# A change to a kernel

A Trainium2 kernel in Tile. Each change is traced through the code before it is run; then its result is given, and at the end why.

## The inputs

From the reference program:

~~~python
kernel_name = 'mk_macaron_d1_jaxref_r8_a7ddfe'
_drawn_inputs = setup_inputs
def setup_inputs(seed: int=0):
    np.random.seed(seed)
    _w = jnp.asarray
    def _L0_attn_setup():
        import jax, jax.numpy as jnp
        import numpy as np
        H = 32
        DN = 128
        DR = 64
        DV = 128
        DQ = DN + DR
        HID = 512
        NEG_INF = -1e+30
        key = jax.random.key(seed)
        k0, k1, k2, k3 = jax.random.split(key, 4)
        B, S = (4, 128)
        hidden_states = jax.random.normal(k0, (B, S, HID), dtype=jnp.float32)
        wq = jax.random.normal(k1, (HID, H * DQ), dtype=jnp.float32) * 0.02
        wkv = jax.random.normal(k2, (HID, H * (DN + DV) + DR), dtype=jnp.float32) * 0.02
        wo = jax.random.normal(k3, (H * DV, HID), dtype=jnp.float32) * 0.02
        return {'hidden_states': hidden_states, 'wq': wq, 'wkv': wkv, 'wo': wo}
    _L0_attn_in = _L0_attn_setup()
    def _L0_ffn_setup():
        import jax, jax.numpy as jnp
        import numpy as np
        BATCH, SEQ, D = (2, 256, 512)
        K, TOPK, RANK = (64, 16, 16)
        ALPHA = 32.0
        SCALING = ALPHA / RANK
        key = jax.random.key(seed)
        k1, k2, k3, k4 = jax.random.split(key, 4)
        x = jax.random.normal(k1, (BATCH, SEQ, D), dtype=jnp.float32)
        A = jax.random.normal(k2, (K, RANK, D), dtype=jnp.float32) * 0.02
        B = jax.random.normal(k3, (K, D, RANK), dtype=jnp.float32) * 0.02
        Wr = jax.random.normal(k4, (K, D), dtype=jnp.float32) * 0.02
        return {'x': x, 'A': A, 'B': B, 'Wr': Wr}
    _L0_ffn_in = _L0_ffn_setup()
    _d = {'L0_attn_hidden_states': _L0_attn_in['hidden_states'], 'L0_attn_wq': _L0_attn_in['wq'], 'L0_attn_wkv': _L0_attn_in['wkv'], 'L0_attn_wo': _L0_attn_in['wo'], 'L0_ffn_A': _L0_ffn_in['A'], 'L0_ffn_B': _L0_ffn_in['B'], 'L0_ffn_Wr': _L0_ffn_in['Wr']}
    _x0 = _d['L0_attn_hidden_states']
    _d['L0_attn_hidden_states'] = jax.random.normal(jax.random.fold_in(jax.random.key(seed), 1), (4, 256, 512), dtype=_x0.dtype)
    del _x0
    return _d
def setup_inputs(seed=0):
    import zlib
    import numpy as np
    out = dict(_drawn_inputs(seed))
    spreads = {}
    factors = {'L0_attn_wq': 4.189, 'L0_ffn_A': 2.73, 'L0_ffn_Wr': 2.896}
    for name, (base, spread) in spreads.items():
        noise = np.random.default_rng([zlib.crc32(name.encode()), seed]).standard_normal(out[name].shape)
        drawn = base * np.exp(spread * noise) if base else spread * noise
        out[name] = jnp.asarray(drawn.astype(out[name].dtype))
    for name, factor in factors.items():
        out[name] = (out[name] * factor).astype(out[name].dtype)
    return out
~~~

## The kernel

This version passes the check below.

~~~python
from contextlib import ExitStack
import concourse.bass as bass
import concourse.tile as tile
from concourse import mybir
from concourse._compat import with_exitstack
from concourse.masks import make_identity
F32 = mybir.dt.float32
AF = mybir.ActivationFunctionType
ALU = mybir.AluOpType
AX = mybir.AxisListType
P = 128
B, S, D = 4, 256, 512
N = B * S
NT = N // P
DC = D // P
H, DN, DR, DV = 32, 128, 64, 128
DQ = DN + DR
HG = 2
NG = H // HG
E, R = 64, 16
KR = E * R
KC = KR // P
SCALE = DQ ** -0.5
EPS = 1e-5
MASKED = -1e30
TAKEN = -3e38
@with_exitstack
def macaron_kernel(
    ctx: ExitStack,
    tc: tile.TileContext,
    x_in: bass.AP,
    wq: bass.AP,
    wkv: bass.AP,
    wo: bass.AP,
    a_t: bass.AP,
    b_t: bass.AP,
    wr_t: bass.AP,
    out: bass.AP,
):
    nc = tc.nc
    const = ctx.enter_context(tc.tile_pool(name="const", bufs=1))
    small = ctx.enter_context(tc.tile_pool(name="small", bufs=4))
    xscope = ctx.enter_context(ExitStack())
    xpool = xscope.enter_context(tc.tile_pool(name="xop", bufs=1))
    vpool = xscope.enter_context(tc.tile_pool(name="wv", bufs=1))
    ps_mm = ctx.enter_context(tc.tile_pool(name="ps_mm", bufs=5, space=bass.MemoryType.PSUM))
    ps_s = ctx.enter_context(tc.tile_pool(name="ps_s", bufs=1, space=bass.MemoryType.PSUM))
    ps_t = ctx.enter_context(tc.tile_pool(name="ps_t", bufs=2, space=bass.MemoryType.PSUM))
    x = const.tile([P, NT, D], F32, tag="x", name="x")
    def load_x(ts):
        for t in ts:
            nc.sync.dma_start(x[:, t, :], x_in[t * P : (t + 1) * P, :])
    load_x((0, 1))
    wr_sb = const.tile([P, DC, E], F32, tag="wr", name="wr_sb")
    nc.sync.dma_start(wr_sb, wr_t.rearrange("(c p) e -> p c e", p=P))
    ident = const.tile([P, P], F32, tag="ident", name="ident")
    make_identity(nc, ident)
    eps = const.tile([P, 1], F32, tag="eps", name="eps")
    nc.gpsimd.memset(eps, EPS)
    warm = const.tile([P, 1], F32, tag="warm", name="warm")
    nc.scalar.activation(warm, eps, AF.Sqrt)
    zeros = const.tile([P, P], F32, tag="zeros", name="zeros")
    nc.vector.memset(zeros, 0.0)
    idle = ps_s.tile([P, 512], F32, tag="s", name="idle")
    for _ in range(14):
        nc.tensor.matmul(idle[:, 0:P], lhsT=zeros, rhs=zeros, start=True, stop=True)
    mask = const.tile([P, 3, P], F32, tag="mask", name="mask")
    nc.gpsimd.memset(mask, 0.0)
    for blk in (0, 2):
        nc.gpsimd.affine_select(
            out=mask[:, blk, :],
            in_=mask[:, blk, :],
            compare_op=ALU.is_ge,
            fill=MASKED,
            base=0,
            pattern=[[-1, P]],
            channel_multiplier=1,
        )
    mask_f = mask.rearrange("p b k -> p (b k)")
    def norm_stats(ts, name):
        n = len(ts)
        mv = small.tile([P, n, 2], F32, tag="mv", name=f"mv_{name}")
        for j, t in enumerate(ts):
            st = small.tile([P, nc.vector.BN_STATS_DIM], F32, tag="st", name=f"st_{name}_{t}")
            tc.keep_in_program_order(nc.vector.bn_stats(out=st, in_=x[:, t, :]))
            nc.vector.bn_aggr(out=mv[:, j, :], in_=st)
        std = small.tile([P, n], F32, tag="std", name=f"std_{name}")
        nc.scalar.activation(std, mv[:, :, 1], AF.Sqrt, bias=eps)
        minus = small.tile([P, n], F32, tag="minus", name=f"minus_{name}")
        nc.scalar.mul(minus, mv[:, :, 0], -1.0)
        rstd = small.tile([P, n], F32, tag="rstd", name=f"rstd_{name}")
        nc.vector.reciprocal(rstd, std)
        bias = small.tile([P, n], F32, tag="bias", name=f"bias_{name}")
        for j in range(n):
            nc.scalar.mul(bias[:, j : j + 1], minus[:, j : j + 1], rstd[:, j : j + 1])
        return [(rstd[:, j : j + 1], bias[:, j : j + 1]) for j in range(n)]
    def normed(pool, ts, name):
        made = []
        for t, (rstd, bias) in zip(ts, norm_stats(ts, f"{name}_{ts[0]}")):
            xn = pool.tile([P, D], F32, tag="xn", name=f"xn_{name}_{t}")
            nc.scalar.activation(xn, x[:, t, :], AF.Identity, bias=bias, scale=rstd)
            made.append(xn)
        return made
    def transposed(xn, dst, name):
        pt = ps_t.tile([P, DC, P], F32, tag="pt", name=f"ptx_{name}")
        for c in range(DC):
            nc.tensor.transpose(pt[:, c, :], xn[:, c * P : (c + 1) * P], ident)
        nc.scalar.copy(dst, pt if dst.ndim == 3 else pt.rearrange("p (o c) k -> p o c k", o=2))
        return pt
    STEPS = (
        ("M1", 0, True, (0,)),
        ("M2", 2, True, (5,)),
        ("M6", 0, False, (2,)),
        ("M5", 1, True, (1,)),
        ("M7", 0, False, (4,)),
        ("M3", 1, False, (3,)),
        ("M4", 0, False, (6,)),
    )
    STEPS_LATE = (
        ("M1", 0, True, (0,)),
        ("M2", 2, True, (5,)),
        ("M3", 3, True, (2,)),
        ("M5", 1, True, (3, 7)),
        ("M6", 0, False, (3,)),
        ("M7", 0, False, (4,)),
        ("M4", 0, False, (6,)),
    )
    READS = (
        (0, 0, 0), (1, 1, 0), (0, 1, 0), (0, 1, 1), (1, 1, 1), (0, 0, 1), (1, 0, 0), (1, 1, 2)
    )
    LAST = (3, 4, 5, 6)
    def left_sums(eng, s, a11, a12, a21, a22, *of):
        s3 = s[3] if len(s) > 3 else a21
        r11, r12, r21, r22 = of or (a11, a12, a21, a22)
        eng.tensor_tensor(s[0], r21, r22, ALU.add)
        eng.tensor_tensor(s[1], s[0], r11, ALU.subtract)
        eng.tensor_tensor(s[2], r12, s[1], ALU.subtract)
        eng.tensor_tensor(s3, r11, r21, ALU.subtract)
        return {"M1": a11, "M2": a12, "M3": s[2], "M4": a22, "M5": s[0], "M6": s[1], "M7": s3}
    def right_sums(eng, t, b11, b12, b21, b22, late=None):
        late = late or eng
        eng.tensor_tensor(b12, b12, b11, ALU.subtract)
        eng.tensor_tensor(t[0], b22, b12, ALU.subtract)
        late.tensor_tensor(t[1], t[0], b11, ALU.subtract)
        late.tensor_tensor(t[2], b21, t[0], ALU.subtract)
        return {"M1": b11, "M2": b21, "M3": b22, "M4": t[2], "M5": b12, "M6": t[0], "M7": t[1]}
    def seven(product, read, name, steps=STEPS):
        banks = {}
        for m, b, first, reads in steps:
            if first:
                banks[b] = ps_mm.tile([P, 512], F32, tag="mm", name=f"{name}_{b}")
            product(m, banks[b], first)
            for r in reads:
                read(r, banks[b])
            yield
    def take(steps, n):
        for _ in range(n):
            next(steps, None)
    def load_experts(scope, name, side, eng, between=None):
        pool = scope.enter_context(
            tc.tile_pool(name=f"{name}_w", bufs=1, side=side, reuse_waits="tile")
        )
        b_sb = pool.tile([P, KC, D], F32, tag="b", name=f"b_{name}")
        bt = pool.tile([P, 3, 4, 256], F32, tag="bt", name=f"bt_{name}")
        a_sb = pool.tile([P, DC, KR], F32, tag="a", name=f"a_{name}")
        at = pool.tile([P, 3, 2, 512], F32, tag="at", name=f"at_{name}")
        a_v = a_t.rearrange("(c p) k -> p c k", p=P)
        b_v = b_t.rearrange("(c p) d -> p c d", p=P)
        def a_block(k, n):
            return slice(2 * k, 2 * k + 2), slice(512 * n, 512 * n + 512)
        def b_block(k, n):
            return slice(4 * k, 4 * k + 4), slice(256 * n, 256 * n + 256)
        for kn in ((0, 0), (1, 0), (1, 1), (0, 1)):
            c, e = a_block(*kn)
            nc.sync.dma_start(a_sb[:, c, e], a_v[:, c, e])
        if between is not None:
            between()
        for k in range(2):
            c = slice(4 * k, 4 * k + 4)
            nc.sync.dma_start(b_sb[:, c, :], b_v[:, c, :])
        every = [(k, n) for k in range(2) for n in range(2)]
        a_of = [a_sb[(slice(None), *a_block(*kn))] for kn in every]
        b_of = [b_sb[(slice(None), *b_block(*kn))] for kn in every]
        return (
            lambda: right_sums(eng, [at[:, i] for i in range(3)], *a_of, late=nc.gpsimd),
            lambda: right_sums(nc.gpsimd, [bt[:, i] for i in range(3)], *b_of),
        )
    def ffn(name, pairs, a_sums, b_sums, after, late):
        with ExitStack() as scope:
            work = scope.enter_context(
                tc.tile_pool(name=f"{name}_work", bufs=2, side="right", reuse_waits="tile")
            )
            def gates(n, ps):
                sc = work.tile([P, E], F32, tag="sc", name=f"sc_{n}")
                nc.vector.tensor_copy(sc, ps[:, 0:E])
                top = work.tile([P, 8], F32, tag="top", name=f"top_{n}")
                nc.vector.max(out=top, in_=sc)
                left = work.tile([P, E], F32, tag="left", name=f"left_{n}")
                nc.vector.match_replace(
                    out=left, in_to_replace=top, in_values=sc, imm_value=TAKEN
                )
                top2 = work.tile([P, 8], F32, tag="top2", name=f"top2_{n}")
                nc.vector.max(out=top2, in_=left)
                left2 = work.tile([P, E], F32, tag="left2", name=f"left2_{n}")
                nc.vector.match_replace(
                    out=left2, in_to_replace=top2, in_values=left, imm_value=TAKEN
                )
                nmax = work.tile([P, 1], F32, tag="nmax", name=f"nmax_{n}")
                nc.vector.tensor_scalar_mul(nmax, top[:, 0:1], -1.0)
                ex = ps[:, E : 2 * E]
                nc.scalar.activation(ex, sc, AF.Exp, bias=nmax)
                gate = work.tile([P, E], F32, tag="gate", name=f"gate_{n}", bufs=4)
                den = work.tile([P, 1], F32, tag="den", name=f"den_{n}")
                nc.vector.scalar_tensor_tensor(
                    gate, left2, TAKEN, ex, ALU.is_equal, ALU.mult, accum_out=den
                )
                rden = work.tile([P, 1], F32, tag="rden", name=f"rden_{n}")
                nc.vector.reciprocal(rden, den)
                nc.scalar.mul(gate, gate, rden)
                return gate
            def prepare(pair):
                n = f"{name}_{pair[0]}"
                tokens = normed(work, pair, name)
                yield
                xt = work.tile([P, 2, DC, P], F32, tag="fxT", name=f"fxT_{n}")
                pt = [transposed(tokens[i], xt[:, i], f"{name}_{t}") for i, t in enumerate(pair)]
                xs = work.tile([P, 4, 2, P], F32, tag="fxs", name=f"fxs_{n}")
                left = left_sums(
                    nc.vector,
                    [xs[:, i] for i in range(4)],
                    *(xt[:, i, k : k + 2] for i in range(2) for k in (0, 2)),
                    pt[0][:, 0:2],
                    pt[0][:, 2:4],
                    xt[:, 1, 0:2],
                    pt[1][:, 2:4],
                )
                lefts.append(left)
                yield
                gate = []
                for i, t in enumerate(pair):
                    ps = ps_mm.tile([P, 512], F32, tag="mm", name=f"pr_{name}_{t}")
                    for c in range(DC):
                        nc.tensor.matmul(
                            ps[:, :E],
                            lhsT=xt[:, i, c, :],
                            rhs=wr_sb[:, c, :],
                            start=(c == 0),
                            stop=(c == DC - 1),
                        )
                    gate.append(gates(f"{name}_{t}", ps))
                gated_by.append(gate)
            def hidden(pair, left, hgs):
                n = f"{name}_{pair[0]}"
                hg = hgs[pair] = work.tile([P, 2, KR], F32, tag="hg", name=f"hg_{n}")
                def product(m, ps, first):
                    for c in range(2):
                        nc.tensor.matmul(
                            ps,
                            lhsT=left[m][:, c, :],
                            rhs=a_right[m][:, c, :],
                            start=first and c == 0,
                            stop=c == 1,
                            skip_group_check=True,
                        )
                def read(r, ps):
                    i, j, adds = READS[r]
                    to = hg[:, i, j * 512 : (j + 1) * 512]
                    if adds == 1:
                        nc.vector.tensor_tensor(to, to, ps, ALU.add)
                    elif adds:
                        nc.vector.tensor_copy(to, ps)
                    else:
                        nc.scalar.copy(to, ps)
                steps = STEPS_LATE if late and pair == pairs[0] else STEPS
                yield from seven(product, read, f"ph_{n}", steps)
            def gated(hg, gate):
                ek = E // 2
                for j in range(2):
                    for i in range(2):
                        to = hg[:, i, j * 512 : (j + 1) * 512].rearrange("p (e r) -> p e r", r=R)
                        nc.gpsimd.tensor_tensor(
                            to,
                            to,
                            gate[i][:, j * ek : (j + 1) * ek].unsqueeze(2).to_broadcast([P, ek, R]),
                            ALU.mult,
                        )
            def turned(pair, hg):
                n = f"{name}_{pair[0]}"
                hgT = work.tile([P, 2, KC, P], F32, tag="hgT", name=f"hgT_{n}")
                hs = work.tile([P, 3, 4, P], F32, tag="hs", name=f"hs_{n}", bufs=1)
                s1, s2, s4 = (hs[:, i] for i in range(3))
                a11, a12, a21, a22 = (hgT[:, i, j : j + 4] for i in range(2) for j in (0, 4))
                for i, j in ((1, 0), (1, 1), (0, 0), (0, 1)):
                    pt = ps_t.tile([P, 4, P], F32, tag="pt", name=f"pth_{n}_{i}_{j}")
                    for c in range(4):
                        cc = j * 4 + c
                        nc.tensor.transpose(pt[:, c, :], hg[:, i, cc * P : (cc + 1) * P], ident)
                    nc.scalar.copy(hgT[:, i, j * 4 : j * 4 + 4, :], pt)
                    if (i, j) == (1, 1):
                        nc.vector.tensor_tensor(s1, a21, pt, ALU.add)
                    elif (i, j) == (0, 0):
                        nc.vector.tensor_tensor(s2, s1, pt, ALU.subtract)
                        nc.vector.tensor_tensor(a21, pt, a21, ALU.subtract)
                    elif (i, j) == (0, 1):
                        nc.vector.tensor_tensor(s4, pt, s2, ALU.subtract)
                return {
                    "M1": a11, "M2": a12, "M3": s4, "M4": a22, "M5": s1, "M6": s2, "M7": a21
                }
            def back(pair, left, b_right):
                n = f"{name}_{pair[0]}"
                def product(m, ps, first):
                    for c in range(4):
                        nc.tensor.matmul(
                            ps[:, 0:256],
                            lhsT=left[m][:, c, :],
                            rhs=b_right[m][:, c, :],
                            start=first and c == 0,
                            stop=c == 3,
                            skip_group_check=True,
                        )
                def read(r, ps):
                    i, j, _ = READS[r]
                    to = x[:, pair[i], j * 256 : (j + 1) * 256]
                    nc.vector.tensor_tensor(to, to, ps[:, 0:256], ALU.add)
                yield from seven(product, read, f"po_{n}")
            n = len(pairs)
            hgs, lefts, gated_by = {}, [], []
            tokens = prepare(pairs[0])
            take(tokens, 1)
            yield
            take(tokens, 2)
            a_right = a_sums()
            for u in range(n + 1):
                hid = hidden(pairs[u], lefts[u], hgs) if u < n else iter(())
                tokens = prepare(pairs[u + 1]) if u + 1 < n else iter(())
                take(hid, 1)
                take(tokens, 1)
                take(hid, 2)
                take(tokens, 1)
                take(hid, 1)
                take(tokens, 1)
                if 1 < u < n:
                    after(work, pairs[u - 2])
                if u > 0:
                    left = turned(pairs[u - 1], hgs[pairs[u - 1]])
                take(hid, 3)
                if u < n:
                    gated(hgs[pairs[u]], gated_by[u])
                if u == 0:
                    b_right = b_sums()
                if u > 0:
                    steps = back(pairs[u - 1], left, b_right)
                    take(steps, 4)
                    if u == n:
                        after(work, pairs[u - 2])
                    take(steps, 4)
            after(work, pairs[n - 1])
    wq_v = wq.rearrange("(c p) (h e) -> p c h e", p=P, e=DQ)
    wk_v = wkv[:, : H * DN].rearrange("(c p) (h e) -> p c h e", p=P, e=DN)
    wv_v = wkv[:, H * DN : H * (DN + DV)].rearrange("(c p) (h e) -> p c h e", p=P, e=DV)
    wo_v = wo.rearrange("(h p) d -> p h d", p=P)
    OUTER = {"M1": 0, "M2": 1, "M7": 2, "M4": 3, "M5": 4, "M6": 5, "M3": 6}
    INNER = {"M1": 0, "M2": 1, "M4": 3, "M5": 4, "M6": 5, "M3": 6, "M7": 7}
    xop = xpool.tile([P, 7, 8, S], F32, tag="xop", name="xop")
    def inner_sums(lo, hi):
        o = slice(lo, hi)
        left_sums(nc.vector, [xop[:, o, i] for i in range(4, 8)], *(xop[:, o, i] for i in range(4)))
    def norm_pair(work, pair):
        half, a = divmod(pair[0] // 2, 2)
        sl = slice(2 * a, 2 * a + 2)
        for i, xn in enumerate(normed(work, pair, "a")):
            dst = xop[:, 2 * half : 2 * half + 2, sl, i * P : (i + 1) * P]
            transposed(xn, dst, f"a_{pair[i]}")
        if half:
            left_sums(
                nc.vector, [xop[:, 4 + i, sl] for i in range(3)], *(xop[:, i, sl] for i in range(4))
            )
        elif a:
            inner_sums(0, 2)
    raw, rights, outs = {}, {}, {}
    def load(kind, p):
        if p >= NG:
            return
        pool = opool if kind == "o" else vpool
        w = pool.tile([P, HG, 512], F32, tag="w", name=f"w{kind}_{p}", bufs=2)
        if kind == "o":
            nc.sync.dma_start(w, wo_v[:, p * HG : (p + 1) * HG, :])
        else:
            for j in range(HG):
                nc.sync.dma_start(
                    w[:, j, :].rearrange("p (c e) -> p c e", c=DC), wv_v[:, :, p * HG + j]
                )
        raw[kind, p] = w
    def sums_of(kind, p):
        if p >= NG:
            return
        w = raw[kind, p]
        pool = opool if kind == "o" else vpool
        t = pool.tile([P, 3, 256], F32, tag="t", name=f"t{kind}_{p}", bufs=2 if kind == "o" else 1)
        if kind == "o":
            b = [w[:, k, n * 256 : (n + 1) * 256] for k in range(2) for n in range(2)]
        else:
            b = [w[:, n, k * 256 : (k + 1) * 256] for k in range(2) for n in range(2)]
        rights[kind, p] = right_sums(nc.gpsimd, [t[:, i, :] for i in range(3)], *b)
    def load_qk(p):
        if p >= NG:
            return
        w = {
            m: qkpool.tile([P, 7, P], F32, tag="w", name=f"wqk_{p}_{m}", bufs=8)
            for m in ("M1", "M5", "M2", "M6", "M7", "M3", "M4")
        }
        for m, k, n in (("M1", 0, 0), ("M5", 0, 1), ("M2", 1, 0), ("M3", 1, 1)):
            for i, view in enumerate((wq_v, wk_v)):
                nc.sync.dma_start(
                    w[m][:, i : i + 3 : 2], view[:, 2 * k : 2 * k + 2, p * HG + n, 0:DN]
                )
        right_sums(
            nc.gpsimd,
            [w[m][:, 0:4] for m in ("M6", "M7", "M4")],
            *(w[m][:, 0:4] for m in ("M1", "M5", "M2", "M3")),
        )
        rights["qk", p] = {
            m: right_sums(
                nc.gpsimd,
                [t[:, i] for i in range(4, 7)],
                *(t[:, i] for i in range(4)),
            )
            for m, t in w.items()
        }
    with ExitStack() as scope:
        experts = load_experts(
            scope, "f1", "right", nc.vector, lambda: load_x(range(2, NT))
        )
        load("v", 0)
        for _ in ffn(
            "f1", [(t, t + 1) for t in range(0, NT, 2)], *experts, after=norm_pair, late=True
        ):
            pass
    def right_pool(scope, name):
        return scope.enter_context(
            tc.tile_pool(name=name, bufs=2, side="right", reuse_waits="tile")
        )
    qkpool = right_pool(ctx, "wqk")
    hold = right_pool(ctx, "hold")
    opool = right_pool(ctx, "wo")
    attention = ExitStack()
    work = right_pool(attention, "work")
    pairs = right_pool(attention, "pairs")
    qks, vs, attns = {}, {}, {}
    BLOCK = ((0, 3), (1, 2))
    def chain(*parts):
        for part in parts:
            yield from part
    def make_qk(p):
        if p >= NG:
            return
        right = rights["qk", p]
        dst = qks[p] = pairs.tile([P, 4, 2, 512], F32, tag="qk", name=f"qk_{p}")
        def part(blocks, r):
            i, j, _ = READS[r]
            return dst[:, blocks, j, i * S : (i + 1) * S]
        def stage(ms, read, name):
            def product(n, ps, first):
                for i, m in enumerate(ms):
                    nc.tensor.matmul(
                        ps[:, i * S : (i + 1) * S],
                        lhsT=right[m][n],
                        rhs=xop[:, OUTER[m], INNER[n]],
                        start=first and i == 0,
                        stop=True,
                        skip_group_check=True,
                    )
            def read_all(r, ps):
                read(r, ps[:, 0 : len(ms) * S].rearrange("p (m s) -> p m s", s=S))
            yield from seven(product, read_all, f"pqk_{p}_{name}")
        def fresh(blocks):
            def read(r, ps):
                to = part(blocks, r)
                if READS[r][2]:
                    nc.vector.tensor_tensor(to, to, ps, ALU.add)
                else:
                    nc.scalar.copy(to, ps)
            return read
        def branch(blocks, into=None):
            def read(r, ps):
                to = part(blocks, r)
                of = to if READS[r][2] else part(slice(1, 2), r).to_broadcast(to.shape)
                nc.vector.tensor_tensor(to, of, ps, ALU.add)
                done(r, into)
            return read
        def onto(blocks, into=None):
            def read(r, ps):
                to = part(blocks, r)
                nc.vector.tensor_tensor(to, to, ps, ALU.add)
                done(r, into)
            return read
        def done(r, into):
            if into is not None and r in LAST:
                to, a, b = (part(slice(k, k + 1), r) for k in (into, 1, 2))
                nc.gpsimd.tensor_tensor(to, a, b, ALU.add)
        if p > 0:
            yield from stage(("M1", "M5"), fresh(slice(1, 3)), "a")
            yield from stage(("M2", "M6"), branch(slice(0, 2), 3), "b")
        else:
            nc.gpsimd.memset(dst[:, 2], 0.0)
            yield from stage(("M1",), fresh(slice(1, 2)), "m")
            yield from stage(("M2",), branch(slice(0, 1)), "n")
            yield from stage(("M6", "M5"), onto(slice(1, 3), 3), "a")
        yield from stage(("M7", "M3"), onto(slice(1, 4, 2), 2), "c")
        if p > 0:
            sums_of("v", p + 1)
        load_qk(p + 1)
        yield from stage(("M4",), onto(slice(1, 2)), "d")
    def make_v(p):
        if p >= NG:
            return
        right = rights["v", p]
        dst = vs[p] = pairs.tile([P, NT, HG, DV], F32, tag="v", name=f"v_{p}")
        def product(m, ps, first):
            for t in range(4):
                for c in range(2):
                    nc.tensor.matmul(
                        ps[:, t * P : (t + 1) * P],
                        lhsT=xop[:, OUTER[m], t // 2 * 2 + c, t % 2 * P : (t % 2 + 1) * P],
                        rhs=right[m][:, c * P : (c + 1) * P],
                        start=first and t == 0 and c == 0,
                        stop=c == 1,
                        skip_group_check=True,
                    )
        def read(r, ps):
            i, j, adds = READS[r]
            to = dst[:, i * 4 : (i + 1) * 4, j, :]
            of = ps.rearrange("p (t e) -> p t e", t=4)
            if adds:
                nc.vector.tensor_tensor(to, to, of, ALU.add)
            else:
                nc.scalar.copy(to, of)
        for i, _ in enumerate(seven(product, read, f"pv_{p}")):
            if i == 6 and p > 0:
                load("v", p + 1)
            yield
    def out_sums(p, engs):
        a = attns[p]
        s = hold.tile([P, 3, 512], F32, tag="so", name=f"so_{p}", bufs=1)
        n = 512 // len(engs)
        for k, eng in enumerate(engs):
            left_sums(
                eng,
                [s[:, i, k * n : (k + 1) * n] for i in range(3)],
                *(a[:, j, o + k * n : o + (k + 1) * n] for o in (0, 512) for j in range(2)),
            )
        outs[p] = {
            "M1": a[:, 0, 0:512],
            "M2": a[:, 1, 0:512],
            "M3": s[:, 2],
            "M4": a[:, 1, 512:1024],
            "M5": s[:, 0],
            "M6": s[:, 1],
            "M7": a[:, 0, 512:1024],
        }
    def project(p, u):
        right = rights["o", p]
        def product(m, ps, first):
            for tt in range(2):
                nc.tensor.matmul(
                    ps[:, tt * 256 : (tt + 1) * 256],
                    lhsT=outs[p][m][:, (2 * u + tt) * P : (2 * u + tt + 1) * P],
                    rhs=right[m],
                    start=first and tt == 0,
                    stop=True,
                    skip_group_check=True,
                )
        def read(r, ps):
            i, j, _ = READS[r]
            to = x[:, i * 4 + 2 * u : i * 4 + 2 * u + 2, j * 256 : (j + 1) * 256]
            nc.vector.tensor_tensor(to, to, ps.rearrange("p (t d) -> p t d", t=2), ALU.add)
        yield from seven(product, read, f"po_{p}_{u}")
    def probs(h, b):
        n = f"{h}_{b}"
        p, j = divmod(h, HG)
        half, a = divmod(b, 2)
        qT, kT = (qks[p][:, BLOCK[half][j], i, a * S : (a + 1) * S] for i in range(2))
        ps = ps_s.tile([P, 512], F32, tag="s", name=f"ps_{n}")
        nc.tensor.matmul(ps[:, 0:P], lhsT=qT[:, 0:P], rhs=kT[:, 0:P], start=True, stop=True)
        nc.tensor.matmul(ps[:, P : 3 * P], lhsT=qT[:, P : 2 * P], rhs=kT, start=True, stop=True)
        s = work.tile([P, 3 * P], F32, tag="s", name=f"s_{n}", bufs=3)
        least = small.tile([P, 2], F32, tag="least", name=f"least_{n}")
        den = small.tile([P, 2], F32, tag="aden", name=f"aden_{n}")
        rden = small.tile([P, 2], F32, tag="arden", name=f"arden_{n}")
        parts = (slice(0, P), slice(P, 3 * P))
        for i, cols in enumerate(parts):
            nc.vector.tensor_tensor_reduce(
                out=s[:, cols],
                in0=ps[:, cols],
                in1=mask_f[:, cols],
                scale=-SCALE,
                scalar=-TAKEN,
                op0=ALU.add,
                op1=ALU.min,
                accum_out=least[:, i : i + 1],
            )
        for i, cols in enumerate(parts):
            nc.scalar.activation(
                s[:, cols],
                s[:, cols],
                AF.Exp,
                bias=least[:, i : i + 1],
                scale=-1.0,
                accum_out=den[:, i : i + 1],
            )
        nc.vector.reciprocal(rden, den)
        for i, cols in enumerate(parts):
            nc.scalar.mul(s[:, cols], s[:, cols], rden[:, i : i + 1])
        return s
    def attend(h, b, pr):
        n = f"{h}_{b}"
        p, j = divmod(h, HG)
        if p not in attns:
            attns[p] = hold.tile([P, HG, N], F32, tag="attn", name=f"attn_{p}")
        pt = ps_t.tile([P, 4, P], F32, tag="pt", name=f"ptp_{n}")
        for blk in range(3):
            nc.tensor.transpose(pt[:, blk, :], pr[:, blk * P : (blk + 1) * P], ident)
        pT = work.tile([P, 3 * P], F32, tag="pT", name=f"pT_{n}")
        nc.scalar.copy(pT, pt[:, 0:3, :].rearrange("p b k -> p (b k)"))
        yield
        po = ps_t.tile([P, 512], F32, tag="pt", name=f"pa_{n}")
        nc.tensor.matmul(
            po[:, 0 : 2 * P],
            lhsT=vs[p][:, 2 * b, j, :],
            rhs=pT[:, 0 : 2 * P],
            start=True,
            stop=False,
        )
        nc.tensor.matmul(
            po[:, P : 2 * P],
            lhsT=vs[p][:, 2 * b + 1, j, :],
            rhs=pT[:, 2 * P : 3 * P],
            start=False,
            stop=True,
        )
        nc.scalar.copy(attns[p][:, j, b * S : (b + 1) * S], po[:, 0:S])
    sums_of("v", 0)
    load_qk(0)
    first_qk, first_v = make_qk(0), make_v(0)
    load("v", 1)
    take(first_v, 2)
    take(first_qk, 14)
    inner_sums(4, 6)
    take(first_v, 1)
    inner_sums(2, 4)
    inner_sums(6, 7)
    take(first_qk, 14)
    sums_of("v", 1)
    for k in (2, 2, 1, 1):
        take(first_qk, k)
        take(first_v, 1)
    take(first_qk, 12)
    UNITS = (
        "vvbvv",
        "vvbv",
        "qoqbqoq",
        "qoqbqoq",
        "qoqbqoq",
        "qoqbqoqoq",
        "qoqbqoqoq",
        "qoqqbqoqq",
    )
    LAST_UNITS = ("", "b", "oob", "oob", "oob", "oob", "ooob", "ooob")
    attending = []
    nothing = iter(())
    for p in range(NG):
        load("o", p)
        last = p == NG - 1
        streams = {"q": make_qk(p + 1), "v": make_v(p + 1), "o": nothing}
        for unit in range(HG * B):
            j, b = divmod(unit, B)
            h = p * HG + j
            streams["b"] = nothing
            if len(attending) > last:
                streams["b"] = attending.pop(0)
                take(streams["b"], 1)
            attending.append(attend(h, b, probs(h, b)))
            for k in (LAST_UNITS if last else UNITS)[unit]:
                take(streams[k], 1)
            if unit == last and p > 0:
                out_sums(p - 1, (nc.gpsimd,))
                streams["o"] = chain(*(project(p - 1, u) for u in range(2)))
            if unit == 0 and last:
                xscope.close()
                a_sums, b_sums = load_experts(ctx, "f2", "left", nc.gpsimd)
                a_right, b_right = a_sums(), b_sums()
                experts = (lambda: a_right), (lambda: b_right)
        for k in "qvo":
            take(streams[k], 100)
        sums_of("o", p)
    projecting = [project(NG - 1, u) for u in range(2)]
    outs[NG - 1] = {m: attns[NG - 1][:, j, 0:512] for j, m in enumerate(("M1", "M2"))}
    take(attending[0], 2)
    take(projecting[0], 2)
    take(attending[1], 2)
    take(projecting[1], 2)
    out_sums(NG - 1, (nc.vector, nc.gpsimd))
    attention.close()
    take(projecting[0], 7)
    def store(_, pair):
        for t in pair:
            for d in (slice(0, 256), slice(256, 512)):
                nc.sync.dma_start(out[t * P : (t + 1) * P, d], x[:, t, d])
    second_layer = ffn("f2", [(t, t + 4) for t in range(4)], *experts, after=store, late=False)
    next(second_layer)
    take(projecting[1], 7)
    for _ in second_layer:
        pass
def kernel(
    L0_attn_hidden_states,
    L0_attn_wq,
    L0_attn_wkv,
    L0_attn_wo,
    L0_ffn_A,
    L0_ffn_B,
    L0_ffn_Wr,
):
    import numpy as np
    import concourse.bacc as bacc
    from concourse.bass_utils import run_bass_kernel_spmd
    given = {
        "x": np.asarray(L0_attn_hidden_states).reshape(N, D),
        "wq": np.asarray(L0_attn_wq),
        "wkv": np.asarray(L0_attn_wkv),
        "wo": np.asarray(L0_attn_wo),
        "a_t": np.asarray(L0_ffn_A).reshape(KR, D).T,
        "b_t": np.asarray(L0_ffn_B).transpose(0, 2, 1).reshape(KR, D),
        "wr_t": np.asarray(L0_ffn_Wr).T,
    }
    nc = bacc.Bacc("TRN2", target_bir_lowering=False, num_devices=1)
    arrays, args = {}, []
    for name, a in given.items():
        a = np.ascontiguousarray(a)
        arrays[f"in_{name}"] = a
        args.append(
            nc.dram_tensor(f"in_{name}", a.shape, mybir.dt.from_np(a.dtype), kind="ExternalInput").ap()
        )
    args.append(nc.dram_tensor("out_x", (N, D), F32, kind="ExternalOutput").ap())
    with tile.TileContext(nc) as tc:
        macaron_kernel(tc, *args)
    r = run_bass_kernel_spmd(nc, [arrays], core_ids=[0])
    return r.results[0]["out_x"].reshape(B, S, D)
~~~

## The check

Each version is built for the chip and then run in the instruction-level simulator with its race detector on. The run must end, and the outputs must be finite and agree with the reference within bounds. A version can fail by a data race, a semaphore race, a deadlock, NaN or inf, wrong values, a read of memory that it has not written, or a refusal by the build. The simulator fills memory that was never written with NaN and refuses most reads of bytes that still belong to an earlier tile. Tile gives a tile its slot at its first write; tiles of one tag take their slots in the order in which the code first writes them, while other ready work may be reordered; a deadlock over slots is found when the kernel is built. The race detector takes semaphore waits and drains, with what follows from them, as order. Queue order serves between TensorE's matmuls and transposes, except in the row-tile case below; on another engine it does not order a compute instruction's write after an earlier compute instruction's read, whatever the distance. It also counts as data races, when nothing orders them, two engines on one PSUM bank and 32-partition quadrant, reads included; two matmuls from different row tiles of one tiling mode into one bank and quadrant; and two Pool instructions in which different Q7 cores both read or both write the same 16 partitions, the cores being counted from each operand's start partition. A wait on an engine's compute instruction covers its earlier compute instructions. Most reads of SBUF or PSUM bytes last written under another tensor's name are refused, padding included.

## Change 1, to the kernel above

~~~diff
--- before.py
+++ after.py
@@ -94,12 +94,10 @@
         for j in range(n):
             nc.scalar.mul(bias[:, j : j + 1], minus[:, j : j + 1], rstd[:, j : j + 1])
         return [(rstd[:, j : j + 1], bias[:, j : j + 1]) for j in range(n)]
-    def normed(pool, ts, name):
-        made = []
-        for t, (rstd, bias) in zip(ts, norm_stats(ts, f"{name}_{ts[0]}")):
-            xn = pool.tile([P, D], F32, tag="xn", name=f"xn_{name}_{t}")
+    def normed(pool, ts, name, made=None):
+        made = made or [pool.tile([P, D], F32, tag="xn", name=f"xn_{name}_{t}") for t in ts]
+        for t, xn, (rstd, bias) in zip(ts, made, norm_stats(ts, f"{name}_{ts[0]}")):
             nc.scalar.activation(xn, x[:, t, :], AF.Identity, bias=bias, scale=rstd)
-            made.append(xn)
         return made
     def transposed(xn, dst, name):
         pt = ps_t.tile([P, DC, P], F32, tag="pt", name=f"ptx_{name}")
@@ -333,14 +331,16 @@
             for u in range(n + 1):
                 hid = hidden(pairs[u], lefts[u], hgs) if u < n else iter(())
                 tokens = prepare(pairs[u + 1]) if u + 1 < n else iter(())
+                behind = after(work, pairs[u - 2]) if u > 1 else iter(())
                 take(hid, 1)
+                take(behind, 1)
                 take(tokens, 1)
                 take(hid, 2)
                 take(tokens, 1)
                 take(hid, 1)
                 take(tokens, 1)
-                if 1 < u < n:
-                    after(work, pairs[u - 2])
+                if u < n:
+                    take(behind, 1)
                 if u > 0:
                     left = turned(pairs[u - 1], hgs[pairs[u - 1]])
                 take(hid, 3)
@@ -350,11 +350,9 @@
                     b_right = b_sums()
                 if u > 0:
                     steps = back(pairs[u - 1], left, b_right)
-                    take(steps, 4)
-                    if u == n:
-                        after(work, pairs[u - 2])
-                    take(steps, 4)
-            after(work, pairs[n - 1])
+                    take(behind, 1)
+                    take(steps, 8)
+        yield from after(None, pairs[n - 1])
     wq_v = wq.rearrange("(c p) (h e) -> p c h e", p=P, e=DQ)
     wk_v = wkv[:, : H * DN].rearrange("(c p) (h e) -> p c h e", p=P, e=DN)
     wv_v = wkv[:, H * DN : H * (DN + DV)].rearrange("(c p) (h e) -> p c h e", p=P, e=DV)
@@ -368,7 +366,11 @@
     def norm_pair(work, pair):
         half, a = divmod(pair[0] // 2, 2)
         sl = slice(2 * a, 2 * a + 2)
-        for i, xn in enumerate(normed(work, pair, "a")):
+        last = pair[1] == NT - 1
+        where = [xop[:, 6, k : k + 2, :].rearrange("p a s -> p (a s)") for k in (4, 6)]
+        tokens = normed(work, pair, "a", where if last else None)
+        yield
+        for i, xn in enumerate(tokens):
             dst = xop[:, 2 * half : 2 * half + 2, sl, i * P : (i + 1) * P]
             transposed(xn, dst, f"a_{pair[i]}")
         if half:
@@ -432,10 +434,10 @@
             scope, "f1", "right", nc.vector, lambda: load_x(range(2, NT))
         )
         load("v", 0)
-        for _ in ffn(
+        first_layer = ffn(
             "f1", [(t, t + 1) for t in range(0, NT, 2)], *experts, after=norm_pair, late=True
-        ):
-            pass
+        )
+        take(first_layer, 2)
     def right_pool(scope, name):
         return scope.enter_context(
             tc.tile_pool(name=name, bufs=2, side="right", reuse_waits="tile")
@@ -645,6 +647,7 @@
     load("v", 1)
     take(first_v, 2)
     take(first_qk, 14)
+    take(first_layer, 1)
     inner_sums(4, 6)
     take(first_v, 1)
     inner_sums(2, 4)
@@ -703,6 +706,7 @@
     attention.close()
     take(projecting[0], 7)
     def store(_, pair):
+        yield
         for t in pair:
             for d in (slice(0, 256), slice(256, 512)):
                 nc.sync.dma_start(out[t * P : (t + 1) * P, d], x[:, t, d])
~~~

### Trace

1. The diff, hunk by hunk.
 - `normed`: makes its `xn` tiles up front, or takes them as `made`. Tag `xn`, shape [128, 512], pool `work`.
 - `ffn` loop: `after` becomes a generator `behind`. One take stands before the `tokens` step, one after the third `tokens` take, and one before `back`.
 - `ffn` tail: `yield from after(None, pairs[n - 1])`, outside the `with` that holds `work`.
 - `norm_pair`: a yield between `normed` and the transposes. The last pair uses `xop[:, 6, 4:6]` and `xop[:, 6, 6:8]` as its two tokens.
 - `first_layer`: kept as a generator and advanced by 2.
 - Later: `take(first_layer, 1)` before `inner_sums(4, 6)`.
 - `store`: a yield at its head.

2. `normed`. `made or [pool.tile(...) ...]` only names tiles; a slot comes at the first write, the `nc.scalar.activation(xn, ...)`. The activation is still AF.Identity with rstd and bias as [P, 1] operands, SBUF to SBUF. Calling `tile()` earlier therefore moves no slot.

3. Generator counts. `norm_pair` has one yield: the first `next` runs the stats and activations, the second runs transposes and sums and ends, and a third take returns None through `next(steps, None)`. With n = 4:
 - u = 0, 1: `behind` is `iter(())`.
 - u = 2: pair 0, takes 1 and 2 do the work, take 3 is empty.
 - u = 3: pair 1, the same.
 - u = 4: pair 2, take 1 at the head; the `u < n` take is skipped; the take before `back` finishes it.
 `take(steps, 8)` exhausts the seven steps of `back`. At u the pair `pairs[u - 2]` was completed by `back` at u - 1, so the moved read of x sees final values. No pair is lost.

4. The tail. `take(first_layer, 2)`: the first `next` reaches the bare `yield`; the second runs all the u and stops in `norm_pair(None, (6, 7))`. `pair[1] == NT - 1` is 7 == 7, so `where` is used and `pool` None is never touched. Other pools used there are `small` and `ps_t`, both on `ctx`. Does closing `f1_work` too early matter? Its tiles are not used after the scope; this closes.

5. `xop[:, 6, 4:8]` as scratch. Each view is [P, 2, 256] contiguous, so `p (a s)` gives 512. Writers of these bytes: the two activations, then `inner_sums(6, 7)`, which writes indices 4 to 7 of outer 6. The second half of `norm_pair` writes `xop[:, 2:4, 2:4]` and `xop[:, 4:7, 2:4]`, apart from 4:8. Its transposes read the scratch before `inner_sums(6, 7)` in code order, so the tracked write-after-read orders them. Reads of outer 6 elsewhere come in M3 stages, later. Between the two takes, `take(first_v, 2)` runs M1 and M2 (outer 0 and 1) and `take(first_qk, 14)` runs stages "m" and "n" (outer 0 and 1); both are finished by pairs 0 and 1, `inner_sums(0, 2)` included. The third step of `first_v` is M6, outer 5, after `take(first_layer, 1)`. Nothing is read before it is written.

6. `store` with a yield. In `f2`, each store still issues after the `back` that wrote its pair, and the last pair is stored by the `for _ in second_layer` loop. It uses no pool. This closes.

7. The moved first take against `xn` slots. `work` has `bufs=2`, and `xn` passes no `bufs`, so two slots serve both callers: `xn_f1_*` of `prepare` and `xn_a_*` of `norm_pair`. Do both hold them at one time? Only where `u > 1` and `u + 1 < n`: u = 2. By hand in f1:
 - u = 1: `prepare(pairs[2])` writes `xn_f1_4`, `xn_f1_5`; their transposes follow in the second `tokens` take, so both slots become free.
 - u = 2, `take(behind, 1)`: `xn_a_0`, `xn_a_1` are written and fill both slots. Their readers, the transposes, wait in the second `behind` take.
 - u = 2, first `take(tokens, 1)`: `normed(work, (6, 7), "f1")` writes `xn_f1_6`, `xn_f1_7`. Each needs a slot, so each must follow the transposes of `xn_a_0` or of `xn_a_1`.
 - second `take(tokens, 1)`: transposes of `xn_f1_6`, `xn_f1_7` into `ptx_f1_6`, `ptx_f1_7`, tag `pt`.
 - second `take(behind, 1)`: transposes of `xn_a_0`, `xn_a_1` into `ptx_a_0`, `ptx_a_1`, also tag `pt`.

8. Can the scheduler lift the `xn_a` transposes above the `xn_f1` ones? Their inputs would be ready. But `ptx_a_0` and `ptx_f1_6` share the tag `pt` of `ps_t`, and tiles of one tag are first written in code order: `ptx_f1_6`, `ptx_f1_7`, then `ptx_a_0`, `ptx_a_1`. So `ptx_a_0` cannot be written before `ptx_f1_6`. Likewise the `xn` order puts `xn_a_0`, `xn_a_1` ahead of `xn_f1_6`, so the token tiles cannot jump in first.

9. The cycle: write of `xn_f1_6` waits for release of `xn_a_0`; that waits for the transposes into `ptx_a_0`; that waits for the first write of `ptx_f1_6`; that reads `xn_f1_6`. A second free `pt` slot does not help, since the order of first writes binds, not the count. Before the change `after` ran wholly after the third `tokens` take, so at u = 2 the `xn_f1_6` and `xn_f1_7` transposes stood ahead of every `xn_a` write and no such loop existed.

10. Other u. At u = 3, `tokens` is empty, so `behind` holds the two slots alone. At u = 4 also. In `f2`, `store` takes no `xn`. `small` has four slots per tag; the statistics of the two callers use `mv`, `std`, `minus`, `rstd`, `bias` once each, and are consumed by activations; at u = 2 two generations fit. The loop lies only at f1, u = 2, and once is enough.

11. Weighing. The scratch in `xop`, the closed scope and the generator counts hold. The slot cycle over `xn` and `pt` does not depend on timing: it is fixed by two slots and by first-write order. The build, which allocates slots while ordering, is expected to find no instruction that can proceed and to report a deadlock, before any value is computed.

Verdict before the run: it deadlocks (chance of passing: 4 in 100).

### Result

The version deadlocked.

~~~text
DeadlockException: Deadlock detected!
Tile wv_2_1441 (needed by I-1442, InstDMACopy from kernel.py::392) is waiting for a slot of tag 'w' of pool 'wv' (bufs=2); all of that tag's slots are held by wv_0_135, wv_1_1074.
Tile tv_1_1227 (needed by I-1229, InstTensorTensor from kernel.py::141) is waiting for a slot of tag 't' of pool 'wv' (bufs=1); all of that tag's slots are held by tv_0_1022.
Tile xn_f1_6_560 (needed by I-578, InstActivation from kernel.py::100) is waiting for a slot of tag 'xn' of pool 'f1_work' (bufs=2); all of that tag's slots are held by xn_a_0_540, xn_a_1_541.
If the tiles on a line above must be live at the same time, raise bufs= for their tag or give some of them another tag.
  line 748, in kernel: with tile.TileContext(nc) as tc:
~~~

## Trying a fix

Steps 7 to 9 found it: `xn_f1_6_560` waits at I-578 on the two `xn` slots held by `xn_a_0_540` and `xn_a_1_541`. The repair must order the token transposes before the `xn_a` writes; moving the early take adds no space.

~~~diff
--- before.py
+++ after.py
@@ -334,8 +334,8 @@
                 behind = after(work, pairs[u - 2]) if u > 1 else iter(())
                 take(hid, 1)
-                take(behind, 1)
                 take(tokens, 1)
                 take(hid, 2)
                 take(tokens, 1)
+                take(behind, 1)
                 take(hid, 1)
                 take(tokens, 1)
~~~

At u = 2, `xn_f1_6` and `xn_f1_7` are now written and transposed before `xn_a_0` and `xn_a_1` take the slots, and first-write order agrees in `xn` and `pt`. The normalization still precedes its own transposes by a `hid` and a `tokens` take. No tile grows, and the take counts stay. The remaining risk is a fault in the untouched tail or the `xop` scratch that the deadlock hid; the trace's ordering there appears sound. Chance of passing: 88 in 100.

The patched version passed the check.

The run confirms that the deadlock is gone and that no further fault was behind it for the check; the patched version was not run on a chip. Moving the early take cures the slot cycle. It gives up the head start of the `after` normalization over the `tokens` normalization and transposes and two `hid` steps. That order is not the only repair, as the "must" before the patch has it: a separate tag for `norm_pair`'s tokens, untried, would also break the cycle, provided that its slots still fit in SBUF.

## Why change 1 failed

The rule, from the stated behaviour of Tile, is that tiles of one tag are first written in code order. A full tag blocks its next writer until the last accesses of one of the held tiles, here its readers, have run, and those readers cannot pass an output tile of their own tag that stands earlier in the code. The message's `wv` lines are downstream: the patch leaves that pool and its uses as they were, and it passed.

On a chip. The build stops while the instructions are being ordered, so no program exists and nothing reaches a chip.

The trace in hindsight. The verdict was right, and steps 7 to 9 decided it.

One side remark is false. Step 10 says that `mv`, `std`, `minus`, `rstd`, `bias` "are consumed by activations". In fact `std` is read by `nc.vector.reciprocal`. The conclusion stands: `small` has four slots per tag, and even `st`, which the step omits, needs two per caller.

The result names no `small` tag. The patched version keeps the `xop` scratch, the closed scope and the number of takes, so the conclusions of steps 3 to 6 held there.

To carry over. When a change puts other code between the filling and the reading of pool tiles, count the slots of that tag against what that code writes in the gap, and check whether the delayed readers' output tiles follow, within one tag, tiles that the blocked code must write first.
